# A change to a kernel

A Trainium2 kernel in Tile for eight cores. Each change is traced through the code before it is run; then its result is given, and at the end why.

## The inputs

From the reference program:

~~~python
kernel_name = 'mk_seq_preln_d2_jaxref_r8_dfd815'
~~~

The reference program's inputs, by name, type and shape, before any split over the cores:

~~~text
L0_attn_x: bfloat16 [1, 2048, 128]
L0_attn_Wq: bfloat16 [16, 128]
L0_attn_bq: bfloat16 [16]
L0_attn_Wk: bfloat16 [16, 128]
L0_attn_bk: bfloat16 [16]
L0_attn_Wv: bfloat16 [128, 128]
L0_attn_bv: bfloat16 [128]
L0_attn_gamma: bfloat16 [1]
L0_ffn_gate_w: bfloat16 [128, 64]
L0_ffn_gate_bias: bfloat16 [64]
L0_ffn_all_gate_proj: bfloat16 [64, 128, 96]
L0_ffn_all_up_proj: bfloat16 [64, 128, 96]
L0_ffn_all_down_proj: bfloat16 [64, 96, 128]
L0_ffn_sh_gate: bfloat16 [128, 192]
L0_ffn_sh_up: bfloat16 [128, 192]
L0_ffn_sh_down: bfloat16 [192, 128]
L1_attn_W_off: bfloat16 [128, 64]
L1_attn_b_off: bfloat16 [64]
L1_attn_W_attn: bfloat16 [128, 32]
L1_attn_b_attn: bfloat16 [32]
L1_attn_W_out: bfloat16 [128, 128]
L1_attn_b_out: bfloat16 [128]
L1_ffn_gate_w: bfloat16 [8, 128]
L1_ffn_gate_up_proj: bfloat16 [8, 1024, 128]
L1_ffn_down_proj: bfloat16 [8, 128, 512]
~~~

## The kernel

This version passes the check below.

~~~python
import concourse.bass as bass
from concourse import mybir
F32 = mybir.dt.float32
F32R = mybir.dt.float32r
BF16 = mybir.dt.bfloat16
FP16 = mybir.dt.float16
I32 = mybir.dt.int32
AF = mybir.ActivationFunctionType
ALU = mybir.AluOpType
AX = mybir.AxisListType
ET = mybir.EngineType
EPS = 1e-5
def input_shard_spec():
    return {}
def kernel(tc, ins, outs):
    nc = tc.nc
    out = outs[0]
    V, S, T, G = nc.vector, nc.scalar, nc.tensor, nc.gpsimd
    x = ins["L0_attn_x"]
    with (
        tc.sbuf_pool(name="const", bufs=1) as cp,
        tc.sbuf_pool(name="work", bufs=2) as wp,
        tc.sbuf_pool(name="small", bufs=2) as sp,
        tc.psum_pool(name="ps", bufs=1) as pp,
        tc.manual_schedule(engines={ET.PE, ET.Activation, ET.DVE, ET.Pool, ET.SP}),
    ):
        def big(shape=None):
            return pp.tile(shape or [128, 2, 512], F32, tag="big", bufs=3, name="big")
        def sm(shape, dt=F32):
            return pp.tile(shape, dt, tag="sm", bufs=2, name="sm")
        S.preload_act_table_set("natural_log_exp_and_others")
        pid = S.partition_id()
        xT = cp.tile([128, 1, 2048], BF16, name="xT")
        nc.sync.dma_start_transpose(xT[:], x[0, :, :])
        xo = cp.tile([128, 2, 128], BF16, name="xo")
        S.dma_start(out=xo[:], in_=x[0, bass.ds(pid * 256, 256), :].rearrange("(a p) d -> p a d", p=128))
        wqk = cp.tile([16, 2, 128], BF16, name="wqk")
        nc.sync.dma_start(out=wqk[:, 1, :], in_=ins["L0_attn_Wk"][:, :])
        nc.sync.dma_start(out=wqk[:, 0, :], in_=ins["L0_attn_Wq"][:, :])
        bqk = cp.tile([16, 2], BF16, name="bqk")
        nc.sync.dma_start(out=bqk[:, 1:2], in_=ins["L0_attn_bk"][:].unsqueeze(1))
        nc.sync.dma_start(out=bqk[:, 0:1], in_=ins["L0_attn_bq"][:].unsqueeze(1))
        wv = cp.tile([128, 128], BF16, name="wv")
        S.dma_start(out=wv[:], in_=ins["L0_attn_Wv"][:, :])
        oneb = cp.tile([128, 128], BF16, name="oneb")
        V.memset(oneb[:], 1.0)
        pw = sm([128, 128])
        for _ in range(33):
            T.matmul(pw[:], oneb[:], oneb[:], start=True, stop=True)
        ones32 = cp.tile([128, 128], F32, name="ones32")
        G.memset(ones32[:], 1.0)
        id32 = cp.tile([128, 128], F32, name="id32")
        G.affine_select(id32[:], ones32[:], [[-1, 128]], ALU.is_equal, 0.0, base=0, channel_multiplier=1)
        wT = cp.tile([128, 2, 4, 32], BF16, name="wT")
        G.memset(wT[:], 0.0)
        rep = cp.tile([16, 4, 32], BF16, name="rep")
        G.memset(rep[:], 0.0)
        kz = cp.tile([128, 4, 512], BF16, name="kz")
        G.memset(kz[:], 0.0)
        Va = cp.tile([128, 16, 8, 17], BF16, name="Va")
        G.memset(Va[:, :, :, 16:17], 1.0)
        bvb = cp.tile([128, 128], BF16, name="bvb")
        G.dma_start(out=bvb[:], in_=ins["L0_attn_bv"][:].partition_broadcast(128))
        gam = cp.tile([128, 1], BF16, name="gam")
        G.dma_start(out=gam[:], in_=ins["L0_attn_gamma"][:].partition_broadcast(128))
        gwb = cp.tile([128, 64], BF16, name="gwb")
        G.dma_start(out=gwb[:], in_=ins["L0_ffn_gate_w"][:, :])
        gbb = cp.tile([128, 64], BF16, name="gbb")
        G.dma_start(out=gbb[:], in_=ins["L0_ffn_gate_bias"][:].partition_broadcast(128))
        onec = cp.tile([128, 128], BF16, name="onec")
        V.memset(onec[:], 1.0 / 128)
        epst = cp.tile([128, 1], F32, name="epst")
        V.memset(epst[:], EPS)
        neg4 = cp.tile([1, 128], BF16, name="neg4")
        V.memset(neg4[:], -4.0)
        cmat = cp.tile([128, 128], BF16, name="cmat")
        V.tensor_scalar(cmat[:], id32[:], -1.0 / 128, None, ALU.add)
        idb = cp.tile([128, 128], BF16, name="idb")
        V.tensor_copy(idb[:], id32[:])
        V.tensor_copy(rep[:, :, 0:16], id32[0:16, 0:16].unsqueeze(1).broadcast_to([16, 4, 16]))
        idh = cp.tile([128, 128], FP16, name="idh")
        V.tensor_scalar(idh[:], id32[:], 4.0, None, ALU.mult)
        hmask = cp.tile([128, 8], F32, name="hmask")
        V.tensor_reduce(hmask[:], id32[:].rearrange("p (c a b) -> p a c b", c=4, b=2)[:, 0:8], AX.XY, ALU.add)
        sq = wp.tile([128, 2048], BF16, name="sq", tag="A", bufs=1)
        sqo = cp.tile([128, 256], BF16, name="sqo")
        xoT = cp.tile([128, 256], BF16, name="xoT")
        wqkc = cp.tile([16, 2, 128], BF16, name="wqkc")
        xcs = [sm([128, 512]), sm([128, 512]), big(), big()]
        bo = big()
        for c in range(4):
            xc = xcs[c][:] if c < 2 else xcs[c][:, 0, :]
            T.matmul(xc, cmat[:], xT[:, 0, c * 512:(c + 1) * 512], start=True, stop=True)
            S.activation(sq[:, c * 512:(c + 1) * 512], xc, AF.Square)
        pt = sm([128, 256], BF16)
        for hf in range(2):
            T.transpose(pt[:, hf * 128:(hf + 1) * 128], xo[:, hf, :], idb[:])
        V.tensor_copy(xoT[:], pt[:])
        T.matmul(bo[:, 0, 0:256], cmat[:], xoT[:], start=True, stop=True)
        S.activation(sqo[:], bo[:, 0, 0:256], AF.Square)
        kv = big()
        sc = 0.2 / 2 ** 0.5
        ws = sp.tile([16, 2], F32, name="ws")
        V.tensor_reduce(ws[:], wqk[:], AX.X, ALU.add)
        V.tensor_scalar(ws[:], ws[:], 1.0 / 128, None, ALU.mult)
        V.tensor_scalar(wqkc[:, 0, :], wqk[:, 0, :], ws[:, 0:1], sc, ALU.subtract, ALU.mult)
        V.tensor_scalar(wqkc[:, 1, :], wqk[:, 1, :], ws[:, 1:2], None, ALU.subtract)
        pt = sm([128, 2, 16], BF16)
        T.transpose(pt[:, 0, :], wqkc[:, 0, :], idb[0:16, 0:16])
        T.transpose(pt[:, 1, :], wqkc[:, 1, :], idb[0:16, 0:16])
        V.tensor_copy(wT[:, :, :, 0:16], pt[:].unsqueeze(2).broadcast_to([128, 2, 4, 16]))
        pb = sm([128, 2])
        T.matmul(pb[:], rep[:].rearrange("p a b -> p (a b)"), bqk[:], start=True, stop=True)
        bqk32 = cp.tile([128, 2], F32, name="bqk32")
        V.tensor_scalar(bqk32[:, 0:1], pb[:, 0:1], sc, None, ALU.mult)
        V.tensor_copy(bqk32[:, 1:2], pb[:, 1:2])
        for c in range(4):
            T.matmul(kv[32 * c:32 * c + 32, 0, :], onec[:, 0:32], sq[:, c * 512:(c + 1) * 512], start=True, stop=True, tile_position=(0, 32 * c))
        for c in range(4):
            T.matmul(kv[32 * c:32 * c + 32, 1, :], wT[:, 1, 0, :], xT[:, 0, c * 512:(c + 1) * 512], start=True, stop=True, tile_position=(0, 32 * c))
        lnk = wp.tile([128, 512], F32, name="lnk", tag="hid", bufs=4)
        S.activation(lnk[:], kv[:, 0, :], AF.Ln, bias=epst[:])
        S.activation(lnk[:], lnk[:], AF.Exp, scale=-0.5)
        bo2 = sm([128, 256])
        T.matmul(bo2[:], onec[:], sqo[:], start=True, stop=True)
        T.matmul(bo[:, 1, 0:256], wT[:, 0].rearrange("p a b -> p (a b)"), xoT[:], start=True, stop=True)
        lno = wp.tile([128, 256], F32, name="lno", tag="hid", bufs=4)
        S.activation(lno[:], bo2[:], AF.Ln, bias=epst[:])
        S.activation(lno[:], lno[:], AF.Exp, scale=-0.5)
        kf = wp.tile([128, 512], F32, name="kf", tag="hid", bufs=4)
        V.tensor_tensor(kf[:], kv[:, 1, :], lnk[:], ALU.mult)
        for c in range(4):
            rs = slice(32 * c, 32 * c + 16)
            if c in (1, 3):
                S.activation(kz[rs, c, :], kf[rs, :], AF.Identity, bias=bqk32[rs, 1:2])
            else:
                V.tensor_scalar(kz[rs, c, :], kf[rs, :], bqk32[rs, 1:2], None, ALU.add)
        qf = wp.tile([128, 256], F32, name="qf", tag="hid", bufs=4)
        V.tensor_tensor(qf[:], bo[:, 1, 0:256], lno[:], ALU.mult)
        qT = cp.tile([128, 256], BF16, name="qT")
        V.tensor_scalar(qT[:], qf[:], bqk32[:, 0:1], None, ALU.add)
        qz = cp.tile([128, 8, 256], BF16, name="qz")
        for h in range(8):
            V.tensor_scalar(qz[:, h, 0:128], qT[:, 0:128], hmask[:, h:h + 1], None, ALU.mult)
        Cq = cp.tile([128, 8, 256], BF16, name="Cq")
        PATH_A = {0, 1, 2}
        tiles = [(hf, nt) for hf in range(2) for nt in range(16)]
        st_ = {}
        def score(i):
            hf, nt = tiles[i]
            s = big()
            st_[i] = [s, None, None]
            c, j = divmod(nt, 4)
            for b in range(2):
                T.matmul(s[:, b, :], kz[:, c, j * 128:(j + 1) * 128], qz[:, 4 * b:4 * b + 4, hf * 128:(hf + 1) * 128], start=True, stop=True)
        def relu(i):
            hf, nt = tiles[i]
            s = st_[i][0]
            r = wp.tile([128, 2, 512], FP16, name="relu", tag="t2k", bufs=3)
            st_[i][1] = r
            if i in PATH_A:
                S.activation(r[:], s[:], AF.Relu)
            else:
                V.scalar_tensor_tensor(r[:].rearrange("p a (h m) -> p (a h) m", m=128), s[:].rearrange("p a (h m) -> p (a h) m", m=128), 0.0, Cq[:, :, hf * 128:(hf + 1) * 128], ALU.max, ALU.subtract)
        def pre():
            for i in range(3):
                score(i)
            for i in range(3):
                relu(i)
        kab = sp.tile([128, 1], F32, name="kab")
        V.tensor_reduce(kab[:], kf[:], AX.X, ALU.max, apply_absolute_value=True)
        qa = cp.tile([16, 256], BF16, name="qa")
        V.scalar_tensor_tensor(qa[:], qT[0:16], -1.0, qT[0:16], ALU.mult, ALU.max)
        bka = sp.tile([16, 1], F32, name="bka")
        V.scalar_tensor_tensor(bka[:], bqk32[0:16, 1:2], -1.0, bqk32[0:16, 1:2], ALU.mult, ALU.max)
        pre()
        pk = sm([1, 128])
        T.transpose(pk[:], kab[:], id32[:])
        kr = sp.tile([1, 32], F32, name="kr")
        V.tensor_reduce(kr[:], pk[:].rearrange("p (c r) -> p r c", c=4), AX.X, ALU.max)
        pk2 = sm([16, 1])
        T.matmul(pk2[:], kr[:, 0:16], ones32[0:1, 0:1], start=True, stop=True)
        kmx = sp.tile([16, 1], F32, name="kmx")
        V.tensor_scalar(kmx[:], pk2[:], bka[:], 1.25 * 1.02, ALU.add, ALU.mult)
        hk = cp.tile([16, 8, 128], BF16, name="hk")
        V.tensor_scalar(hk[:], hmask[0:16, :].unsqueeze(2).broadcast_to([16, 8, 128]), kmx[:], None, ALU.mult)
        def shift(hf):
            ms = slice(hf * 128, (hf + 1) * 128)
            for k in range(2):
                b = sm([128, 4, 128])
                for h in range(4):
                    T.matmul(b[:, h, :], hk[:, 4 * k + h, :], qa[:, ms], start=(h == 0), stop=(h == 3), skip_group_check=True)
                V.tensor_scalar(Cq[:, 4 * k:4 * k + 4, ms], b[:], -18.75, 13.0, ALU.add, ALU.max)
                yield
        def q_second():
            for h in range(8):
                V.tensor_scalar(qz[:, h, 128:256], qT[:, 128:256], hmask[:, h:h + 1], None, ALU.mult)
                if h % 2:
                    yield
        wvc = cp.tile([128, 128], BF16, name="wvc")
        wvT = cp.tile([128, 128], BF16, name="wvT")
        wvs = sp.tile([128, 1], F32, name="wvs")
        rc = cp.tile([128, 16], F32, name="rc")
        def values_prep():
            V.tensor_reduce(wvs[:], wv[:], AX.X, ALU.add)
            V.tensor_scalar(wvs[:], wvs[:], 1.0 / 128, None, ALU.mult)
            V.tensor_scalar(wvc[:], wv[:], wvs[:], None, ALU.subtract)
            pt = sm([128, 128], BF16)
            T.transpose(pt[:], wvc[:], idb[:])
            V.tensor_copy(wvT[:], pt[:])
            pv = sm([128, 16])
            for j in range(16):
                T.matmul(pv[:, j:j + 1], sq[:, j * 128:(j + 1) * 128], onec[:, 0:1], start=(j == 0), stop=(j == 15), skip_group_check=True)
            S.activation(rc[:], pv[:], AF.Ln, bias=epst[:])
            S.activation(rc[:], rc[:], AF.Exp, scale=-0.5)
        def values(c):
            vr = sm([128, 4, 8, 16])
            for j in range(4):
                n = c * 4 + j
                T.matmul(vr[:, j].rearrange("p a b -> p (a b)"), xT[:, 0, n * 128:(n + 1) * 128], wvT[:], start=(j == 0), stop=(j == 3), skip_group_check=True)
            V.tensor_tensor(Va[:, c * 4:(c + 1) * 4, :, 0:16], vr[:], rc[:, c * 4:(c + 1) * 4].unsqueeze(2).unsqueeze(3).broadcast_to([128, 4, 8, 16]), ALU.mult)
        Wg = cp.tile([128, 6144], BF16, name="Wg")
        Wu = cp.tile([128, 6144], BF16, name="Wu")
        Wd = cp.tile([128, 48, 128], BF16, name="Wd")
        shg = cp.tile([128, 192], BF16, name="shg")
        shu = cp.tile([128, 192], BF16, name="shu")
        shd = cp.tile([96, 2, 128], BF16, name="shd")
        def weight_loads():
            q = nc.sync
            q.dma_start(out=shg[:], in_=ins["L0_ffn_sh_gate"][:, :])
            q.dma_start(out=shu[:], in_=ins["L0_ffn_sh_up"][:, :])
            q.dma_start(out=shd[:], in_=ins["L0_ffn_sh_down"][:, :].rearrange("(a p) d -> p a d", a=2))
            q.dma_start(out=Wg[:].rearrange("p (e h) -> p e h", h=96), in_=ins["L0_ffn_all_gate_proj"][:, :, :].rearrange("e d h -> d e h"))
            q.dma_start(out=Wu[:].rearrange("p (e h) -> p e h", h=96), in_=ins["L0_ffn_all_up_proj"][:, :, :].rearrange("e d h -> d e h"))
            q.dma_start(out=Wd[:], in_=ins["L0_ffn_all_down_proj"][:, :, :].rearrange("e h d -> (e h) d").rearrange("(p c) d -> p c d", c=48))
        gup = cp.tile([128, 1, 8192], BF16, name="gup")
        dnT = cp.tile([128, 4, 1024], BF16, name="dnT")
        woff = cp.tile([128, 64], BF16, name="woff")
        wat = cp.tile([128, 32], BF16, name="wat")
        boff = cp.tile([1, 96], BF16, name="boff")
        wout = cp.tile([128, 128], BF16, name="wout")
        bout = cp.tile([1, 128], BF16, name="bout")
        gw1 = cp.tile([8, 128], BF16, name="gw1")
        wcat = cp.tile([128, 64], F32, name="wcat")
        bcat = cp.tile([1, 64], F32, name="bcat")
        bout32 = cp.tile([1, 128], F32R, name="bout32")
        one32r = cp.tile([1, 128], F32R, name="one32r")
        g1T = cp.tile([128, 8], F32, name="g1T")
        wsum = cp.tile([1, 128], F32, name="wsum")
        iota16 = cp.tile([128, 16, 32], BF16, name="iota16")
        iota8 = cp.tile([128, 8, 32], BF16, name="iota8")
        gam32 = cp.tile([128, 1], F32, name="gam32")
        gw32 = cp.tile([128, 64], F32, name="gw32")
        def late_loads():
            q = nc.sync
            q.dma_start(out=woff[:], in_=ins["L1_attn_W_off"][:, :])
            q.dma_start(out=wat[:], in_=ins["L1_attn_W_attn"][:, :])
            q.dma_start(out=boff[:, 0:64], in_=ins["L1_attn_b_off"][:].unsqueeze(0))
            q.dma_start(out=boff[:, 64:96], in_=ins["L1_attn_b_attn"][:].unsqueeze(0))
            q.dma_start(out=wout[:], in_=ins["L1_attn_W_out"][:, :])
            q.dma_start(out=bout[:], in_=ins["L1_attn_b_out"][:].unsqueeze(0))
            q.dma_start(out=gw1[:], in_=ins["L1_ffn_gate_w"][:, :])
            q.dma_start_transpose(gup[:], ins["L1_ffn_gate_up_proj"][:, :, :].rearrange("e i d -> (e i) d"))
            q.dma_start_transpose(dnT[:], ins["L1_ffn_down_proj"][:, :, :].rearrange("e d i -> (e d) i"))
            G.tensor_copy(wcat[:, 0:32], woff[:].rearrange("p (a b) -> p a b", b=2)[:, :, 0])
            G.tensor_copy(wcat[:, 32:64], wat[:])
            G.tensor_copy(bcat[:, 0:32], boff[:, 0:64].rearrange("p (a b) -> p a b", b=2)[:, :, 0])
            G.tensor_copy(bcat[:, 32:64], boff[:, 64:96])
            G.tensor_copy(bout32[:], bout[:])
            G.tensor_copy(one32r[:], ones32[0:1, :])
            G.iota(iota16[:], [[1, 16], [0, 32]], base=0, channel_multiplier=0, allow_small_or_imprecise_dtypes=True)
            G.iota(iota8[:], [[1, 8], [0, 32]], base=0, channel_multiplier=0, allow_small_or_imprecise_dtypes=True)
        def late_consts():
            p = sm([1, 128])
            T.matmul(p[:], oneb[:, 0:1], wout[:], start=True, stop=True)
            V.tensor_copy(wsum[:], p[:])
            yield
            p2 = sm([128, 8], BF16)
            T.transpose(p2[:], gw1[:], idb[0:8, 0:8])
            V.tensor_copy(g1T[:], p2[:])
            yield
        base = cp.tile([128, 2, 128], F32, name="base")
        def residual():
            G.tensor_copy(gam32[:], gam[:])
            G.tensor_copy(gw32[:], gwb[:])
            for hf in range(2):
                st = sp.tile([128, 6], F32, name="bst")
                V.bn_stats(st[:], xo[:, hf, :])
                mv = sp.tile([128, 2], F32, name="mv")
                V.bn_aggr(mv[:], st[:])
                r = sp.tile([128, 1], F32, name="r")
                S.activation(r[:], mv[:, 1:2], AF.Ln, bias=epst[:])
                S.activation(r[:], r[:], AF.Exp, scale=-0.5)
                yield
                t = sp.tile([128, 128], F32, name="xn")
                V.tensor_scalar(t[:], xo[:, hf, :], mv[:, 0:1], r[:], ALU.subtract, ALU.mult)
                V.tensor_tensor(t[:], t[:], xo[:, hf, :], ALU.add)
                V.scalar_tensor_tensor(base[:, hf, :], bvb[:], gam32[:], t[:], ALU.mult, ALU.add)
                yield
        def ln_stats(src):
            st = sp.tile([128, 6], F32, name="bst")
            V.bn_stats(st[:], src)
            mv = sp.tile([128, 2], F32, name="mv")
            V.bn_aggr(mv[:], st[:])
            return mv
        def newton(mv, out_):
            a = sp.tile([128, 1], F32, name="nwa")
            V.tensor_scalar(a[:], mv[:, 1:2], EPS, -0.5, ALU.add, ALU.mult)
            yield
            y = out_[:, 0:1]
            iy = y.bitcast(I32)
            V.tensor_scalar(iy, a[:].bitcast(I32), 1, None, ALU.logical_shift_right)
            yield
            V.tensor_scalar(iy, iy, -1, 0x5F3759DF + 0x3FC00000, ALU.mult, ALU.add)
            yield
            t = sp.tile([128, 1], F32, name="nwt")
            for _ in range(3):
                V.scalar_tensor_tensor(t[:], y, a[:], y, ALU.mult, ALU.mult)
                yield
                V.scalar_tensor_tensor(y, t[:], 1.5, y, ALU.add, ALU.mult)
                yield
            V.scalar_tensor_tensor(out_[:, 1:2], mv[:, 0:1], -1.0, y, ALU.mult, ALU.mult)
            yield
        def ln_silu(src, xn):
            st = sp.tile([128, 6], F32, name="bst")
            V.bn_stats(st[:], src)
            yield
            mv = sp.tile([128, 2], F32, name="mv")
            V.bn_aggr(mv[:], st[:])
            yield
            rm = sp.tile([128, 2], F32, name="rm")
            yield from newton(mv, rm)
            S.activation(xn, src, AF.Identity, scale=rm[:, 0:1], bias=rm[:, 1:2])
            yield
        x1 = cp.tile([128, 2, 128], F32, name="x1")
        xn1T = [cp.tile([128, 128], FP16, name=f"xn1T{hf}") for hf in range(2)]
        Mx = cp.tile([128, 2, 128], F32, name="Mx")
        Oacc = {}
        def post(hf, expset):
            O = Oacc[hf]
            rec = sp.tile([128, 8], F32, name="rec")
            V.reciprocal(rec[:], O[:, :, 16])
            yield
            V.tensor_scalar(rec[:], rec[:], gam32[:], None, ALU.mult)
            yield
            t = sp.tile([128, 8, 16], F32, name="ot")
            V.tensor_tensor(t[:], O[:, :, 0:16], rec[:].unsqueeze(2).broadcast_to([128, 8, 16]), ALU.mult)
            yield
            V.tensor_tensor(x1[:, hf, :], t[:].rearrange("p a b -> p (a b)"), base[:, hf, :], ALU.add)
            yield
            xn = sp.tile([128, 128], F32, name="xn")
            if expset:
                mv = ln_stats(x1[:, hf, :])
                yield
                r = sp.tile([128, 1], F32, name="r")
                S.activation(r[:], mv[:, 1:2], AF.Ln, bias=epst[:])
                S.activation(r[:], r[:], AF.Exp, scale=-0.5)
                yield
                V.tensor_scalar(xn[:], x1[:, hf, :], mv[:, 0:1], r[:], ALU.subtract, ALU.mult)
                yield
            else:
                yield from ln_silu(x1[:, hf, :], xn[:])
            pt = sm([128, 128])
            T.transpose(pt[:], xn[:], id32[:])
            yield
            t32 = sp.tile([128, 128], F32, name="t32")
            S.activation(t32[:], pt[:], AF.Copy)
            V.tensor_copy(xn1T[hf][:], pt[:])
            yield
            lg = sm([128, 64])
            T.matmul(lg[:], t32[:], gw32[:], start=True, stop=True)
            yield
            sc_ = sp.tile([128, 64], F32, name="sgs")
            if expset:
                S.activation(sc_[:], lg[:], AF.Exp, scale=-1.0)
                yield
                V.tensor_scalar(sc_[:], sc_[:], 1.0, None, ALU.add)
                yield
                V.reciprocal(sc_[:], sc_[:])
                yield
            else:
                S.activation(sc_[:], lg[:], AF.Tanh, scale=0.5)
                yield
                V.tensor_scalar(sc_[:], sc_[:], 0.5, 0.5, ALU.mult, ALU.add)
                yield
            bi = sp.tile([128, 64], F32, name="sgb")
            V.tensor_tensor(bi[:], sc_[:], gbb[:], ALU.add)
            yield
            m8 = sp.tile([128, 8], F32, name="m8")
            V.max(m8[:], bi[:])
            yield
            mk = sp.tile([128, 64], F32, name="mk")
            ssum = sp.tile([128, 1], F32, name="ssum")
            V.scalar_tensor_tensor(mk[:], bi[:], m8[:, 5:6], sc_[:], ALU.is_ge, ALU.mult, accum_out=ssum[:])
            yield
            V.tensor_scalar(ssum[:], ssum[:], 1e-20, None, ALU.add)
            yield
            V.reciprocal(ssum[:], ssum[:])
            yield
            mk2 = sp.tile([128, 64, 2], F32, name="mk2")
            V.tensor_scalar(mk2[:], mk[:].unsqueeze(2).broadcast_to([128, 64, 2]), ssum[:], 2.5, ALU.mult, ALU.mult)
            yield
            pm = sm([128, 128])
            T.transpose(pm[:], mk2[:].rearrange("p a b -> p (a b)"), id32[:])
            yield
            V.tensor_copy(Mx[:, hf, :], pm[:])
            yield
        def ident(i):
            hf, nt = tiles[i]
            s, r, _ = st_[i]
            for b in range(2):
                T.matmul(s[:, b, :], idh[:], r[:, b, :], start=False, stop=True, skip_group_check=True)
                if i in PATH_A:
                    T.matmul(s[:, b, :], neg4[:], Cq[0:1, 4 * b:4 * b + 4, hf * 128:(hf + 1) * 128], start=False, stop=True, skip_group_check=True)
        def expo(i):
            s = st_[i][0]
            P = wp.tile([128, 8, 128], BF16, name="P", tag="p2k", bufs=3)
            S.activation(P[:].rearrange("p a b -> p (a b)"), s[:].rearrange("p a b -> p (a b)"), AF.Exp)
            st_[i][2] = P
        def av(i):
            hf, nt = tiles[i]
            if nt == 0:
                Oacc[hf] = sm([128, 8, 17])
            P = st_[i][2]
            for h in range(8):
                T.matmul(Oacc[hf][:, h, :], P[:, h, :], Va[:, nt, h, :], start=(nt == 0 and h == 0), stop=(nt == 15), skip_group_check=True)
        late_loads()
        weight_loads()
        side = []
        def pump(n=1):
            for _ in range(n):
                while side:
                    try:
                        next(side[0])
                        break
                    except StopIteration:
                        side.pop(0)
        for _ in shift(0):
            pass
        values_prep()
        values(0)
        side += [residual(), late_consts(), q_second(), shift(1)]
        for i in range(33):
            if i < 32:
                ident(i)
                expo(i)
            if 3 <= i + 2 < 32:
                score(i + 2)
            if i >= 1:
                av(i - 1)
            if 3 <= i + 2 < 32:
                relu(i + 2)
            if i in (1, 4, 7):
                values({1: 1, 4: 2, 7: 3}[i])
            if i == 16:
                side.append(post(0, True))
            pump(2 if i > 1 else 0)
        pump(100)
        x2 = cp.tile([128, 2, 128], F32, name="x2")
        x3 = cp.tile([128, 2, 128], F32, name="x3")
        ob = cp.tile([128, 2, 128], BF16, name="ob")
        x0row = cp.tile([1, 128], F32, name="x0row")
        x0all = cp.tile([1, 8, 128], F32, name="x0all")
        R = cp.tile([128, 128], F32R, name="R")
        facc = {}
        l1out = {}
        def gu0(hf, g):
            b = big([128, 2, 4, 128])
            n, rows = (4, 128) if g else (2, 96)
            for j in range(n):
                for s, W, Wsh in ((0, Wg, shg), (1, Wu, shu)):
                    lhs = W[:].rearrange("p (r c) -> p c r", c=48)[:, (g - 1) * 4 + j, :] if g else Wsh[:, j * 96:(j + 1) * 96]
                    T.matmul(b[0:rows, s, j, :], lhs, xn1T[hf][:], start=(j == 0), stop=(j == n - 1), skip_group_check=True)
            return b
        POOL_G = {1, 3, 5, 6, 8, 10, 11}
        def mid0(hf, g, b):
            n, rows = (4, 128) if g else (2, 96)
            t = wp.tile([128, 4, 128], F32, name="silu", tag="t2k", bufs=3)
            S.activation(t[0:rows, 0:n], b[0:rows, 0, 0:n], AF.Silu)
            h = wp.tile([128, 4, 128], FP16, name="hid", tag="hid", bufs=4)
            if g == 0:
                V.tensor_tensor(h[0:rows, 0:n], b[0:rows, 1, 0:n], t[0:rows, 0:n], ALU.mult)
            else:
                v = wp.tile([128, 4, 128], F32, name="vv", tag="p2k", bufs=3)
                V.tensor_tensor(v[:], b[:, 1], t[:], ALU.mult)
                pump(rate[0])
                eng = G if g in POOL_G else V
                eng.tensor_tensor(h[:], v[:], Mx[:, hf, :].unsqueeze(1).broadcast_to([128, 4, 128]), ALU.mult)
            return h
        def dn0(hf, g, h):
            n, rows = (4, 128) if g else (2, 96)
            if g == 0:
                facc[hf] = sm([128, 128])
            for j in range(n):
                rhs = Wd[:, (g - 1) * 4 + j, :] if g else shd[:, j, :]
                T.matmul(facc[hf][:], h[0:rows, j, :], rhs, start=(g == 0 and j == 0), stop=(g == 12 and j == n - 1), skip_group_check=True)
            if g == 12:
                V.tensor_tensor(x2[:, hf, :], x1[:, hf, :], facc[hf][:], ALU.add)
        def gu1(hf, e):
            b = big([128, 2, 4, 128])
            tb = l1out[hf][0]
            for s in range(2):
                for j in range(4):
                    c0 = e * 1024 + s * 512 + j * 128
                    T.matmul(b[:, s, j, :], gup[:, 0, c0:c0 + 128], tb[:], start=(j == 0), stop=(j == 3), skip_group_check=True)
            return b
        def mid1(hf, e, b):
            t = wp.tile([128, 4, 128], F32, name="silu", tag="t2k", bufs=3)
            S.activation(t[:], b[:, 0], AF.Silu)
            h = wp.tile([128, 4, 128], FP16, name="hid1", tag="hid", bufs=4)
            V.tensor_tensor(h[:], b[:, 1], t[:], ALU.mult)
            return h
        def dn1(hf, e, h):
            if e % 4 == 0:
                facc[hf] = sm([128, 4, 128])
            a = facc[hf]
            for j in range(4):
                T.matmul(a[:, e % 4, :], h[:, j, :], dnT[:, j, e * 128:(e + 1) * 128], start=(e % 4 == 0 and j == 0), stop=(e % 4 == 3 and j == 3), skip_group_check=True)
            if e % 4 == 3:
                cb = l1out[hf][1]
                for k in range(4):
                    ee = e - 3 + k
                    res = x3[:, hf, :] if ee == 0 else facc[("r", hf)]
                    nres = ob[:, hf, :] if ee == 7 else sp.tile([128, 128], F32, name="res")[:]
                    V.scalar_tensor_tensor(nres, a[:, k, :], cb[:, ee:ee + 1], res, ALU.mult, ALU.add)
                    facc[("r", hf)] = nres
        rate = [1]
        def stream(groups, gu, mid, dn, lag, hook):
            n = len(groups)
            bs, hs = {}, {}
            for k in range(min(2, n)):
                bs[k] = gu(*groups[k])
            for k in range(n + lag):
                if k < n:
                    hs[k] = mid(*groups[k], bs.pop(k))
                    if k + 2 < n:
                        bs[k + 2] = gu(*groups[k + 2])
                if k >= lag:
                    dn(*groups[k - lag], hs.pop(k - lag))
                hook(k)
        ccx = {}
        def l1_chain(hf):
            xn = sp.tile([128, 128], F32, name="xn")
            yield from ln_silu(x2[:, hf, :], xn[:])
            if hf == 0:
                V.tensor_copy(x0row[:], xn[0:1, :])
                with tc.collective(replica_groups=[list(range(8))], shared_outs=[x0all[:]], sems=1) as cc:
                    (recv,) = cc.sems
                    cc.remote_dma_broadcast_einops(x0all[:], x0row[:], remote_sem=recv, repeat="R p f -> S p R f")
                    cc.wait_inc(recv, 16, acquire=[x0all[:]])
            pt = sm([128, 128])
            T.transpose(pt[:], xn[:], id32[:])
            yield
            t32 = sp.tile([128, 128], F32, name="t32")
            S.activation(t32[:], pt[:], AF.Copy)
            yield
            z = sm([128, 64])
            T.matmul(z[:], t32[:], wcat[:], start=True, stop=False)
            T.matmul(z[:], ones32[0:1, :], bcat[:], start=False, stop=True)
            yield
            off = sp.tile([128, 32], F32, name="off")
            V.tensor_scalar(off[:], z[:, 0:32], -128.0, 127.0, ALU.max, ALU.min)
            lgt = sp.tile([128, 32], F32, name="lgt")
            V.tensor_copy(lgt[:], z[:, 32:64])
            lg = lgt[:].rearrange("p (h q) -> p h q", q=4)
            a = sp.tile([128, 32], F32, name="ia")
            V.scalar_tensor_tensor(a[:], off[:], -1.0, off[:], ALU.mult, ALU.max)
            yield
            mx = sp.tile([128, 8], F32, name="mx")
            V.tensor_reduce(mx[:], lg, AX.X, ALU.max)
            ii = sp.tile([128, 32], I32, name="ii")
            V.tensor_copy(ii[:], a[:])
            yield
            d = sp.tile([128, 8, 4], F32, name="dd")
            V.tensor_tensor(d[:], lg, mx[:].unsqueeze(2).broadcast_to([128, 8, 4]), ALU.subtract)
            gt = sp.tile([128, 32], F32, name="gt")
            V.tensor_tensor(gt[:], ii[:], a[:], ALU.is_gt)
            yield
            th = sp.tile([128, 8, 4], F32, name="th")
            S.activation(th[:], d[:], AF.Tanh, scale=0.5)
            sg = sp.tile([128, 32], F32, name="sg")
            V.tensor_scalar(sg[:], off[:], 0.0, -2.0, ALU.is_lt, ALU.mult)
            fl = sp.tile([128, 32], F32, name="fl")
            V.tensor_tensor(fl[:], ii[:], gt[:], ALU.subtract)
            yield
            V.scalar_tensor_tensor(ii[:], sg[:], 1.0, fl[:], ALU.add, ALU.mult)
            de = sp.tile([128, 8, 4], F32, name="de")
            V.tensor_scalar(de[:], th[:], -1.0, 1.0, ALU.mult, ALU.add)
            yield
            ih = sp.tile([128, 32], I32, name="ih")
            V.tensor_scalar(ih[:], ii[:], 120, 3, ALU.bitwise_and, ALU.logical_shift_right)
            V.reciprocal(de[:], de[:])
            V.tensor_scalar(ii[:], ii[:], 7, None, ALU.bitwise_and)
            yield
            fh = sp.tile([128, 32], BF16, name="fh")
            V.tensor_copy(fh[:], ih[:])
            V.scalar_tensor_tensor(d[:], th[:], 1.0, de[:], ALU.add, ALU.mult)
            flb = sp.tile([128, 32], BF16, name="flb")
            V.tensor_copy(flb[:], ii[:])
            yield
            V.tensor_reduce(mx[:], d[:], AX.X, ALU.add)
            H = wp.tile([128, 16, 32], FP16, name="H16", bufs=1)
            V.tensor_tensor(H[:], iota16[:], fh[:].unsqueeze(1).broadcast_to([128, 16, 32]), ALU.is_equal)
            V.reciprocal(mx[:], mx[:])
            L = wp.tile([128, 8, 32], FP16, name="L8", bufs=1)
            V.tensor_tensor(L[:], iota8[:], flb[:].unsqueeze(1).broadcast_to([128, 8, 32]), ALU.is_equal)
            yield
            w = sp.tile([128, 32], FP16, name="wsm")
            V.tensor_tensor(w[:].rearrange("p (h q) -> p h q", q=4), d[:], mx[:].unsqueeze(2).broadcast_to([128, 8, 4]), ALU.mult)
            yield
            V.tensor_tensor(H[:], H[:], w[:].unsqueeze(1).broadcast_to([128, 16, 32]), ALU.mult)
            yield
            A = wp.tile([128, 128, 32], FP16, name="A", tag="A", bufs=1)
            A4 = A[:].rearrange("p (a b) j -> p a b j", b=8)
            pA = sm([128, 128])
            for q in range(4):
                V.tensor_tensor(A4[:, 4 * q:4 * q + 4], H[:, 4 * q:4 * q + 4].unsqueeze(2).broadcast_to([128, 4, 8, 32]), L[:].unsqueeze(1).broadcast_to([128, 4, 8, 32]), ALU.mult)
                yield
            for j in range(32):
                T.matmul(pA[:], A[:, :, j], idb[:], start=(j == 0), stop=(j == 31))
                if j % 16 == 15:
                    yield
            AT = sp.tile([128, 128], F32R, name="AT")
            V.tensor_copy(AT[:], pA[:])
            yield
            if hf == 0:
                p = sm([128, 128])
                T.matmul(p[:], x0all[0:1, 0, :], wsum[:], start=True, stop=True)
                yield
                V.tensor_copy(R[:], p[:])
                yield
            p = sm([128, 128])
            T.matmul(p[:], AT[:], R[:], start=True, stop=False)
            T.matmul(p[:], one32r[:], bout32[:], start=False, stop=True)
            yield
            V.tensor_tensor(x3[:, hf, :], x2[:, hf, :], p[:], ALU.add)
            yield
            xn = sp.tile([128, 128], F32, name="xn")
            yield from ln_silu(x3[:, hf, :], xn[:])
            pt = sm([128, 128])
            T.transpose(pt[:], xn[:], id32[:])
            yield
            t32 = sp.tile([128, 128], F32, name="t32")
            S.activation(t32[:], pt[:], AF.Copy)
            tb = sp.tile([128, 128], FP16, name="xn3T")
            V.tensor_copy(tb[:], pt[:])
            l1out[hf] = (tb, None)
            yield
            lg = sm([128, 8])
            T.matmul(lg[:], t32[:], g1T[:], start=True, stop=True)
            yield
            l = sp.tile([128, 8], F32, name="l8")
            V.tensor_copy(l[:], lg[:])
            yield
            m8 = sp.tile([128, 8], F32, name="m8")
            V.max(m8[:], l[:])
            yield
            b = sp.tile([128, 1], F32, name="b1")
            V.tensor_tensor(b[:], m8[:, 0:1], m8[:, 1:2], ALU.add)
            yield
            V.tensor_scalar(b[:], b[:], -0.5, None, ALU.mult)
            yield
            th = sp.tile([128, 8], F32, name="th8")
            S.activation(th[:], l[:], AF.Tanh, bias=b[:])
            yield
            V.tensor_scalar(th[:], th[:], 0.5, 0.5, ALU.mult, ALU.add)
            yield
            cb = sp.tile([128, 8], F32, name="cb")
            V.scalar_tensor_tensor(cb[:], l[:], m8[:, 1:2], th[:], ALU.is_ge, ALU.mult)
            l1out[hf] = (tb, cb)
            yield
        S.preload_act_table_set("silu_and_others")
        def hook(k):
            pump(rate[0])
        side.append(post(1, False))
        rate[0] = 2
        stream([(0, g) for g in range(13)], gu0, mid0, dn0, 3, hook)
        pump(200)
        side.append(l1_chain(0))
        rate[0] = 3
        stream([(1, g) for g in range(13)], gu0, mid0, dn0, 3, hook)
        pump(200)
        side.append(l1_chain(1))
        rate[0] = 6
        stream([(0, e) for e in range(8)], gu1, mid1, dn1, 2, hook)
        pump(200)
        rate[0] = 0
        stream([(1, e) for e in range(8)], gu1, mid1, dn1, 2, hook)
        oall = cp.tile([128, 8, 2, 128], BF16, name="oall")
        with tc.collective(replica_groups=[list(range(8))], shared_outs=[oall[:]], sems=1) as cc:
            (recv,) = cc.sems
            cc.remote_dma_broadcast_einops(oall[:], ob[:], remote_sem=recv, repeat="R p a f -> S p R a f")
            cc.wait_inc(recv, 16, acquire=[oall[:]])
        nc.sync.dma_start(out=out[0, :, :].rearrange("(r a p) d -> p r a d", r=8, p=128), in_=oall[:])
~~~

## The check

Each version is built for the chip and then run in the instruction-level simulator with its race detector on. The run must end, and the outputs must be finite and agree with the reference within bounds. A version can fail by a data race, a semaphore race, a deadlock, NaN or inf, wrong values, a read of memory that it has not written, or a refusal by the build. The simulator fills memory that was never written with NaN and refuses most reads of bytes that still belong to an earlier tile. Tile gives a tile its slot at its first write; tiles of one tag take their slots in the order in which the code first writes them, while other ready work may be reordered; a deadlock over slots is found when the kernel is built. The race detector takes semaphore waits and drains, with what follows from them, as order. Queue order serves between TensorE's matmuls and transposes, except in the row-tile case below; on another engine it does not order a compute instruction's write after an earlier compute instruction's read, whatever the distance. It also counts as data races, when nothing orders them, two engines on one PSUM bank and 32-partition quadrant, reads included; two matmuls from different row tiles of one tiling mode into one bank and quadrant; and two Pool instructions in which different Q7 cores both read or both write the same 16 partitions, the cores being counted from each operand's start partition. A wait on an engine's compute instruction covers its earlier compute instructions. Most reads of SBUF or PSUM bytes last written under another tensor's name are refused, padding included.

## Change 1, to the kernel above

~~~diff
--- before.py
+++ after.py
@@ -44,9 +44,11 @@
         S.dma_start(out=wv[:], in_=ins["L0_attn_Wv"][:, :])
         oneb = cp.tile([128, 128], BF16, name="oneb")
         V.memset(oneb[:], 1.0)
-        pw = sm([128, 128])
-        for _ in range(33):
-            T.matmul(pw[:], oneb[:], oneb[:], start=True, stop=True)
+        pw = pp.tile([128, 2, 512], F32, tag="big", bufs=3, name="pw")
+        def warm(n):
+            for _ in range(n):
+                T.matmul(pw[:, 0, 0:128], oneb[:], oneb[:], start=True, stop=True)
+        warm(33)
         ones32 = cp.tile([128, 128], F32, name="ones32")
         G.memset(ones32[:], 1.0)
         id32 = cp.tile([128, 128], F32, name="id32")
@@ -55,6 +57,8 @@
         G.memset(wT[:], 0.0)
         rep = cp.tile([16, 4, 32], BF16, name="rep")
         G.memset(rep[:], 0.0)
+        neg4 = cp.tile([128, 128], BF16, name="neg4")
+        G.memset(neg4[:], 0.0)
         kz = cp.tile([128, 4, 512], BF16, name="kz")
         G.memset(kz[:], 0.0)
         Va = cp.tile([128, 16, 8, 17], BF16, name="Va")
@@ -67,12 +71,12 @@
         G.dma_start(out=gwb[:], in_=ins["L0_ffn_gate_w"][:, :])
         gbb = cp.tile([128, 64], BF16, name="gbb")
         G.dma_start(out=gbb[:], in_=ins["L0_ffn_gate_bias"][:].partition_broadcast(128))
+        gam32 = cp.tile([128, 1], F32, name="gam32")
+        gw32 = cp.tile([128, 64], F32, name="gw32")
         onec = cp.tile([128, 128], BF16, name="onec")
         V.memset(onec[:], 1.0 / 128)
         epst = cp.tile([128, 1], F32, name="epst")
         V.memset(epst[:], EPS)
-        neg4 = cp.tile([1, 128], BF16, name="neg4")
-        V.memset(neg4[:], -4.0)
         cmat = cp.tile([128, 128], BF16, name="cmat")
         V.tensor_scalar(cmat[:], id32[:], -1.0 / 128, None, ALU.add)
         idb = cp.tile([128, 128], BF16, name="idb")
@@ -82,66 +86,85 @@
         V.tensor_scalar(idh[:], id32[:], 4.0, None, ALU.mult)
         hmask = cp.tile([128, 8], F32, name="hmask")
         V.tensor_reduce(hmask[:], id32[:].rearrange("p (c a b) -> p a c b", c=4, b=2)[:, 0:8], AX.XY, ALU.add)
+        hmB = cp.tile([128, 8, 128], BF16, name="hmB")
+        V.tensor_copy(hmB[:], hmask[:].unsqueeze(2).broadcast_to([128, 8, 128]))
+        V.memset(neg4[0:1, :], -4.0)
+        sc = 0.2 / 2 ** 0.5
+        wqkc = cp.tile([16, 2, 128], BF16, name="wqkc")
+        ws = sp.tile([16, 2], F32, name="ws")
+        V.tensor_reduce(ws[:], wqk[:], AX.X, ALU.add)
+        V.tensor_scalar(ws[:], ws[:], 1.0 / 128, None, ALU.mult)
+        V.tensor_scalar(wqkc[:, 1, :], wqk[:, 1, :], ws[:, 1:2], None, ALU.subtract)
+        V.tensor_scalar(wqkc[:, 0, :], wqk[:, 0, :], ws[:, 0:1], sc, ALU.subtract, ALU.mult)
         sq = wp.tile([128, 2048], BF16, name="sq", tag="A", bufs=1)
         sqo = cp.tile([128, 256], BF16, name="sqo")
         xoT = cp.tile([128, 256], BF16, name="xoT")
-        wqkc = cp.tile([16, 2, 128], BF16, name="wqkc")
         xcs = [sm([128, 512]), sm([128, 512]), big(), big()]
-        bo = big()
         for c in range(4):
             xc = xcs[c][:] if c < 2 else xcs[c][:, 0, :]
             T.matmul(xc, cmat[:], xT[:, 0, c * 512:(c + 1) * 512], start=True, stop=True)
             S.activation(sq[:, c * 512:(c + 1) * 512], xc, AF.Square)
-        pt = sm([128, 256], BF16)
+        pt = pp.tile([128, 256], BF16, tag="sm", bufs=2, name="pto")
         for hf in range(2):
             T.transpose(pt[:, hf * 128:(hf + 1) * 128], xo[:, hf, :], idb[:])
         V.tensor_copy(xoT[:], pt[:])
-        T.matmul(bo[:, 0, 0:256], cmat[:], xoT[:], start=True, stop=True)
-        S.activation(sqo[:], bo[:, 0, 0:256], AF.Square)
-        kv = big()
-        sc = 0.2 / 2 ** 0.5
-        ws = sp.tile([16, 2], F32, name="ws")
-        V.tensor_reduce(ws[:], wqk[:], AX.X, ALU.add)
-        V.tensor_scalar(ws[:], ws[:], 1.0 / 128, None, ALU.mult)
-        V.tensor_scalar(wqkc[:, 0, :], wqk[:, 0, :], ws[:, 0:1], sc, ALU.subtract, ALU.mult)
-        V.tensor_scalar(wqkc[:, 1, :], wqk[:, 1, :], ws[:, 1:2], None, ALU.subtract)
+        bo = sm([128, 512])
+        T.matmul(bo[:, 0:256], cmat[:], xoT[:], start=True, stop=True)
+        S.activation(sqo[:], bo[:, 0:256], AF.Square)
+        kvv = big()
+        for c in range(4):
+            T.matmul(kvv[32 * c:32 * c + 32, 0, :], onec[:, 0:32], sq[:, c * 512:(c + 1) * 512], start=True, stop=True, tile_position=(0, 32 * c))
+        lnk = wp.tile([128, 512], F32, name="lnk", tag="hid", bufs=4)
+        S.activation(lnk[:], kvv[:, 0, :], AF.Ln, bias=epst[:])
+        S.activation(lnk[:], lnk[:], AF.Exp, scale=-0.5)
         pt = sm([128, 2, 16], BF16)
         T.transpose(pt[:, 0, :], wqkc[:, 0, :], idb[0:16, 0:16])
         T.transpose(pt[:, 1, :], wqkc[:, 1, :], idb[0:16, 0:16])
         V.tensor_copy(wT[:, :, :, 0:16], pt[:].unsqueeze(2).broadcast_to([128, 2, 4, 16]))
-        pb = sm([128, 2])
-        T.matmul(pb[:], rep[:].rearrange("p a b -> p (a b)"), bqk[:], start=True, stop=True)
+        kv = sm([128, 512])
+        for c in range(4):
+            T.matmul(kv[32 * c:32 * c + 32, :], wT[:, 1, 0, :], xT[:, 0, c * 512:(c + 1) * 512], start=True, stop=True, tile_position=(0, 32 * c))
+        bo2 = big()
+        T.matmul(bo2[:, 0, 0:256], onec[:], sqo[:], start=True, stop=True)
+        T.matmul(bo2[:, 0, 256:512], wT[:, 0].rearrange("p a b -> p (a b)"), xoT[:], start=True, stop=True)
+        lno = wp.tile([128, 256], F32, name="lno", tag="hid", bufs=4)
+        S.activation(lno[:], bo2[:, 0, 0:256], AF.Ln, bias=epst[:])
+        S.activation(lno[:], lno[:], AF.Exp, scale=-0.5)
+        pv = sm([128, 32])
+        T.matmul(pv[:, 24:26], rep[:].rearrange("p a b -> p (a b)"), bqk[:], start=True, stop=False, skip_group_check=True)
+        for j in range(16):
+            T.matmul(pv[:, j:j + 1], sq[:, j * 128:(j + 1) * 128], onec[:, 0:1], start=False, stop=False, skip_group_check=True)
+        for j in range(2):
+            T.matmul(pv[:, 16 + j:17 + j], sqo[:, j * 128:(j + 1) * 128], onec[:, 0:1], start=False, stop=False, skip_group_check=True)
+            T.matmul(pv[:, 18 + j:19 + j], xoT[:, j * 128:(j + 1) * 128], onec[:, 0:1], start=False, stop=(j == 1), skip_group_check=True)
+        rc = cp.tile([128, 18], F32, name="rc")
+        S.activation(rc[:], pv[:, 0:18], AF.Ln, bias=epst[:])
+        S.activation(rc[:], rc[:], AF.Exp, scale=-0.5)
+        warm(24)
         bqk32 = cp.tile([128, 2], F32, name="bqk32")
-        V.tensor_scalar(bqk32[:, 0:1], pb[:, 0:1], sc, None, ALU.mult)
-        V.tensor_copy(bqk32[:, 1:2], pb[:, 1:2])
-        for c in range(4):
-            T.matmul(kv[32 * c:32 * c + 32, 0, :], onec[:, 0:32], sq[:, c * 512:(c + 1) * 512], start=True, stop=True, tile_position=(0, 32 * c))
-        for c in range(4):
-            T.matmul(kv[32 * c:32 * c + 32, 1, :], wT[:, 1, 0, :], xT[:, 0, c * 512:(c + 1) * 512], start=True, stop=True, tile_position=(0, 32 * c))
-        lnk = wp.tile([128, 512], F32, name="lnk", tag="hid", bufs=4)
-        S.activation(lnk[:], kv[:, 0, :], AF.Ln, bias=epst[:])
-        S.activation(lnk[:], lnk[:], AF.Exp, scale=-0.5)
-        bo2 = sm([128, 256])
-        T.matmul(bo2[:], onec[:], sqo[:], start=True, stop=True)
-        T.matmul(bo[:, 1, 0:256], wT[:, 0].rearrange("p a b -> p (a b)"), xoT[:], start=True, stop=True)
-        lno = wp.tile([128, 256], F32, name="lno", tag="hid", bufs=4)
-        S.activation(lno[:], bo2[:], AF.Ln, bias=epst[:])
-        S.activation(lno[:], lno[:], AF.Exp, scale=-0.5)
+        V.tensor_scalar(bqk32[:, 0:1], pv[:, 24:25], sc, None, ALU.mult)
+        V.tensor_copy(bqk32[:, 1:2], pv[:, 25:26])
+        mo = cp.tile([128, 2], F32, name="mo")
+        V.tensor_copy(mo[:], pv[:, 18:20])
         kf = wp.tile([128, 512], F32, name="kf", tag="hid", bufs=4)
-        V.tensor_tensor(kf[:], kv[:, 1, :], lnk[:], ALU.mult)
-        for c in range(4):
+        V.tensor_tensor(kf[:], kv[:], lnk[:], ALU.mult)
+        def kzw(c, act):
             rs = slice(32 * c, 32 * c + 16)
-            if c in (1, 3):
+            if act:
                 S.activation(kz[rs, c, :], kf[rs, :], AF.Identity, bias=bqk32[rs, 1:2])
             else:
                 V.tensor_scalar(kz[rs, c, :], kf[rs, :], bqk32[rs, 1:2], None, ALU.add)
+        kzw(0, False)
+        kzw(1, True)
         qf = wp.tile([128, 256], F32, name="qf", tag="hid", bufs=4)
-        V.tensor_tensor(qf[:], bo[:, 1, 0:256], lno[:], ALU.mult)
+        V.tensor_tensor(qf[:], bo2[:, 0, 256:512], lno[:], ALU.mult)
         qT = cp.tile([128, 256], BF16, name="qT")
         V.tensor_scalar(qT[:], qf[:], bqk32[:, 0:1], None, ALU.add)
         qz = cp.tile([128, 8, 256], BF16, name="qz")
-        for h in range(8):
-            V.tensor_scalar(qz[:, h, 0:128], qT[:, 0:128], hmask[:, h:h + 1], None, ALU.mult)
+        def q_blocks(hf):
+            ms = slice(hf * 128, (hf + 1) * 128)
+            V.tensor_tensor(qz[:, :, ms], hmB[:], qT[:, ms].unsqueeze(1).broadcast_to([128, 8, 128]), ALU.mult)
+        q_blocks(0)
         Cq = cp.tile([128, 8, 256], BF16, name="Cq")
         PATH_A = {0, 1, 2}
         tiles = [(hf, nt) for hf in range(2) for nt in range(16)]
@@ -162,18 +185,19 @@
                 S.activation(r[:], s[:], AF.Relu)
             else:
                 V.scalar_tensor_tensor(r[:].rearrange("p a (h m) -> p (a h) m", m=128), s[:].rearrange("p a (h m) -> p (a h) m", m=128), 0.0, Cq[:, :, hf * 128:(hf + 1) * 128], ALU.max, ALU.subtract)
-        def pre():
-            for i in range(3):
-                score(i)
-            for i in range(3):
-                relu(i)
+        for i in range(3):
+            score(i)
+        warm(12)
+        for i in range(3):
+            relu(i)
         kab = sp.tile([128, 1], F32, name="kab")
         V.tensor_reduce(kab[:], kf[:], AX.X, ALU.max, apply_absolute_value=True)
+        kzw(2, False)
+        kzw(3, False)
         qa = cp.tile([16, 256], BF16, name="qa")
         V.scalar_tensor_tensor(qa[:], qT[0:16], -1.0, qT[0:16], ALU.mult, ALU.max)
         bka = sp.tile([16, 1], F32, name="bka")
         V.scalar_tensor_tensor(bka[:], bqk32[0:16, 1:2], -1.0, bqk32[0:16, 1:2], ALU.mult, ALU.max)
-        pre()
         pk = sm([1, 128])
         T.transpose(pk[:], kab[:], id32[:])
         kr = sp.tile([1, 32], F32, name="kr")
@@ -183,42 +207,37 @@
         kmx = sp.tile([16, 1], F32, name="kmx")
         V.tensor_scalar(kmx[:], pk2[:], bka[:], 1.25 * 1.02, ALU.add, ALU.mult)
         hk = cp.tile([16, 8, 128], BF16, name="hk")
-        V.tensor_scalar(hk[:], hmask[0:16, :].unsqueeze(2).broadcast_to([16, 8, 128]), kmx[:], None, ALU.mult)
+        V.tensor_scalar(hk[:], hmB[0:16], kmx[:], None, ALU.mult)
         def shift(hf):
             ms = slice(hf * 128, (hf + 1) * 128)
             for k in range(2):
                 b = sm([128, 4, 128])
                 for h in range(4):
                     T.matmul(b[:, h, :], hk[:, 4 * k + h, :], qa[:, ms], start=(h == 0), stop=(h == 3), skip_group_check=True)
+                yield
                 V.tensor_scalar(Cq[:, 4 * k:4 * k + 4, ms], b[:], -18.75, 13.0, ALU.add, ALU.max)
                 yield
         def q_second():
-            for h in range(8):
-                V.tensor_scalar(qz[:, h, 128:256], qT[:, 128:256], hmask[:, h:h + 1], None, ALU.mult)
-                if h % 2:
-                    yield
+            q_blocks(1)
+            yield
+        for _ in shift(0):
+            pass
         wvc = cp.tile([128, 128], BF16, name="wvc")
         wvT = cp.tile([128, 128], BF16, name="wvT")
         wvs = sp.tile([128, 1], F32, name="wvs")
-        rc = cp.tile([128, 16], F32, name="rc")
-        def values_prep():
-            V.tensor_reduce(wvs[:], wv[:], AX.X, ALU.add)
-            V.tensor_scalar(wvs[:], wvs[:], 1.0 / 128, None, ALU.mult)
-            V.tensor_scalar(wvc[:], wv[:], wvs[:], None, ALU.subtract)
-            pt = sm([128, 128], BF16)
-            T.transpose(pt[:], wvc[:], idb[:])
-            V.tensor_copy(wvT[:], pt[:])
-            pv = sm([128, 16])
-            for j in range(16):
-                T.matmul(pv[:, j:j + 1], sq[:, j * 128:(j + 1) * 128], onec[:, 0:1], start=(j == 0), stop=(j == 15), skip_group_check=True)
-            S.activation(rc[:], pv[:], AF.Ln, bias=epst[:])
-            S.activation(rc[:], rc[:], AF.Exp, scale=-0.5)
+        V.tensor_reduce(wvs[:], wv[:], AX.X, ALU.add)
+        V.tensor_scalar(wvs[:], wvs[:], 1.0 / 128, None, ALU.mult)
+        V.tensor_scalar(wvc[:], wv[:], wvs[:], None, ALU.subtract)
         def values(c):
             vr = sm([128, 4, 8, 16])
             for j in range(4):
                 n = c * 4 + j
                 T.matmul(vr[:, j].rearrange("p a b -> p (a b)"), xT[:, 0, n * 128:(n + 1) * 128], wvT[:], start=(j == 0), stop=(j == 3), skip_group_check=True)
             V.tensor_tensor(Va[:, c * 4:(c + 1) * 4, :, 0:16], vr[:], rc[:, c * 4:(c + 1) * 4].unsqueeze(2).unsqueeze(3).broadcast_to([128, 4, 8, 16]), ALU.mult)
+        def wv_prep():
+            pt = sm([128, 128], BF16)
+            T.transpose(pt[:], wvc[:], idb[:])
+            V.tensor_copy(wvT[:], pt[:])
         Wg = cp.tile([128, 6144], BF16, name="Wg")
         Wu = cp.tile([128, 6144], BF16, name="Wu")
         Wd = cp.tile([128, 48, 128], BF16, name="Wd")
@@ -249,8 +268,6 @@
         wsum = cp.tile([1, 128], F32, name="wsum")
         iota16 = cp.tile([128, 16, 32], BF16, name="iota16")
         iota8 = cp.tile([128, 8, 32], BF16, name="iota8")
-        gam32 = cp.tile([128, 1], F32, name="gam32")
-        gw32 = cp.tile([128, 64], F32, name="gw32")
         def late_loads():
             q = nc.sync
             q.dma_start(out=woff[:], in_=ins["L1_attn_W_off"][:, :])
@@ -284,17 +301,11 @@
             G.tensor_copy(gam32[:], gam[:])
             G.tensor_copy(gw32[:], gwb[:])
             for hf in range(2):
-                st = sp.tile([128, 6], F32, name="bst")
-                V.bn_stats(st[:], xo[:, hf, :])
-                mv = sp.tile([128, 2], F32, name="mv")
-                V.bn_aggr(mv[:], st[:])
-                r = sp.tile([128, 1], F32, name="r")
-                S.activation(r[:], mv[:, 1:2], AF.Ln, bias=epst[:])
-                S.activation(r[:], r[:], AF.Exp, scale=-0.5)
-                yield
                 t = sp.tile([128, 128], F32, name="xn")
-                V.tensor_scalar(t[:], xo[:, hf, :], mv[:, 0:1], r[:], ALU.subtract, ALU.mult)
-                V.tensor_tensor(t[:], t[:], xo[:, hf, :], ALU.add)
+                V.tensor_scalar(t[:], xo[:, hf, :], mo[:, hf:hf + 1], rc[:, 16 + hf:17 + hf], ALU.subtract, ALU.mult)
+                yield
+                G.tensor_tensor(t[:], t[:], xo[:, hf, :], ALU.add)
+                yield
                 V.scalar_tensor_tensor(base[:, hf, :], bvb[:], gam32[:], t[:], ALU.mult, ALU.add)
                 yield
         def ln_stats(src):
@@ -411,7 +422,7 @@
             for b in range(2):
                 T.matmul(s[:, b, :], idh[:], r[:, b, :], start=False, stop=True, skip_group_check=True)
                 if i in PATH_A:
-                    T.matmul(s[:, b, :], neg4[:], Cq[0:1, 4 * b:4 * b + 4, hf * 128:(hf + 1) * 128], start=False, stop=True, skip_group_check=True)
+                    T.matmul(s[:, b, :], neg4[:], Cq[:, 4 * b:4 * b + 4, hf * 128:(hf + 1) * 128], start=False, stop=True, skip_group_check=True)
         def expo(i):
             s = st_[i][0]
             P = wp.tile([128, 8, 128], BF16, name="P", tag="p2k", bufs=3)
@@ -435,27 +446,26 @@
                         break
                     except StopIteration:
                         side.pop(0)
-        for _ in shift(0):
-            pass
-        values_prep()
-        values(0)
-        side += [residual(), late_consts(), q_second(), shift(1)]
+        side += [q_second(), shift(1), residual(), late_consts()]
         for i in range(33):
             if i < 32:
                 ident(i)
                 expo(i)
+            if i == 0:
+                wv_prep()
+                values(0)
             if 3 <= i + 2 < 32:
                 score(i + 2)
+                relu(i + 2)
             if i >= 1:
                 av(i - 1)
-            if 3 <= i + 2 < 32:
-                relu(i + 2)
-            if i in (1, 4, 7):
-                values({1: 1, 4: 2, 7: 3}[i])
-            if i == 16:
+            if i in (2, 5, 9):
+                values({2: 1, 5: 2, 9: 3}[i])
+            elif i == 16:
                 side.append(post(0, True))
-            pump(2 if i > 1 else 0)
-        pump(100)
+            elif i > 6:
+                pump(1 if i < 16 else 2)
+        pump(200)
         x2 = cp.tile([128, 2, 128], F32, name="x2")
         x3 = cp.tile([128, 2, 128], F32, name="x3")
         ob = cp.tile([128, 2, 128], BF16, name="ob")
~~~

### Trace

1. The diff, in order.
 - `pw` moves from tag `sm` to tag `big` (`bufs=3`, two PSUM banks per slot). A helper `warm(n)` writes it from three places: `warm(33)`, `warm(24)`, `warm(12)`.
 - `neg4` grows to [128,128], zeroed by Pool, with row 0 set to -4 by DVE. `gam32` and `gw32` are declared earlier.
 - `hmB` is new (bf16, [128,8,128]). The `wqkc` computation moves up.
 - `bo` becomes `sm`. `kvv` (`big`) holds the variance, `kv` (`sm`) the keys, and `bo2` (`big`) the query products.
 - `pv` (`sm`, 32 columns) gathers the statistics and the bias products; `rc` widens to 18 columns; `mo` is new.
 - `kzw` writes `kz` in two stages, and `q_blocks` replaces the per-head loop.
 - `pre()` becomes three scores, `warm(12)`, three relus. `shift` gains a `yield` between its matmuls and its DVE read.
 - Value preparation moves to i = 0 of the loop. `residual` uses `mo`, `rc` and Pool. The `neg4` matmul contracts over 128 rows.
 - The schedule of `values` and `pump` changes.

2. Masks and `neg4`. `G.memset(neg4[:], 0.0)` precedes `V.memset(neg4[0:1, :], -4.0)` under the same tensor name, so Tile records that write-after-write. The new matmul reads all partitions of `Cq`. `shift(0)` fills 128 rows for columns 0:128, and only tiles 0..2 (hf = 0) use this path. Rows 1..127 are multiplied by zero and are finite after the `ALU.max` with 13.0, so the product is still -4 times row 0. This closes.

3. `pv` accumulation. Does the single `start=True` at columns 24:26 harm the other columns? The Trainium skill's PSUM page says the first matmul of a group clears the written bits of the whole bank over its quadrants, and later matmuls overwrite where the bit is clear. Columns 0..15, 16..17 and 18..19 are each written once after that clear. The reads are 0:18, 18:20 and 24:26; columns 20..23 are not read. The widest output covers 128 partitions. The values are right: `sqo` against 1/128 gives the variance and `xoT` against 1/128 gives the mean.

4. Keys in stages. Tiles 0, 1, 2 have c = 0, so `score(0..2)` reads only `kz[:, 0, :]`, written by `kzw(0, False)`. Blocks 2 and 3 are written before the main loop; c = 2 is first scored at tile 8. This closes.

5. Tag `big` up to the scores. First writes come in this order: `pw`, `xcs[2]`, `xcs[3]`, `kvv`, `bo2`, s0, s1, s2. With slots X, Y, Z: `pw` takes X at `warm(33)`, `xcs[2]` Y, `xcs[3]` Z. After their Square reads, `kvv` takes Y and `bo2` takes Z. `kvv` is released by the Ln read, and `bo2` by the `lno` Ln and the `qf` multiply. Then s0 takes Y and s1 takes Z.

6. Where does s2 get its slot? The lines are:
`for i in range(3): score(i)`
`warm(12)`
`for i in range(3): relu(i)`
The third score is s2's first write, so it needs a free slot. A tile is released only after all its accesses, and `warm(12)` still writes `pw`, so X is held. s0 and s1 are held too: their last reads are `expo(0)` and `expo(1)`, which follow `ident(0)` and `ident(1)`. Four tiles are live against three slots.

7. Can `warm(12)` run ahead? It needs only `oneb`, so its data would allow it. But `tc.manual_schedule(engines={ET.PE, ET.Activation, ET.DVE, ET.Pool, ET.SP})` names TensorE, and its evident meaning is that TensorE keeps the code's order. Then `score(2)` waits for `pw`'s release, which follows twelve matmuls standing behind `score(2)` on the same queue. Releasing s0 instead needs `ident(0)`, later still on that queue. The wait has no exit. If the scheduler did reorder `warm(12)`, this place alone would escape, so the rest is checked too.

8. Tag `sm` in setup: `xcs[0]`, `xcs[1]`, `pto`, `bo`, `pt`, `kv`, `pv`, `pk`, `pk2`, then the `shift(0)` tiles. When `pv` is first written, `pt` has had its copy to `wT`, while `kv` is held until `kf`: two live tiles. `pk` follows after `kf` has read `kv`. The two trips of `shift(0)` run to their DVE reads. This closes.

9. Tag `sm` in the main loop. At i = 1, `av(0)` first writes `Oacc[0]`, which keeps one slot until `post(0)` after i = 16. One slot remains.
 - i = 2 and i = 5: `values(1)` and `values(2)` use it and release it in the `Va` multiply.
 - i = 7: `pump(1)` runs `q_blocks(1)` and yields.
 - i = 8: `pump(1)` exhausts `q_second` and enters `shift(1)`. It writes `b` with four matmuls and stops at the new `yield`, before `V.tensor_scalar(Cq[...], b[:], ...)`.
 - i = 9: `values(3)` writes `vr = sm([128, 4, 8, 16])`. Both slots are held, by `Oacc[0]` and `b`.
 - i = 10: only here does `pump` issue the DVE read that releases `b`.

10. Is that a cycle? TensorE's `vr` matmuls wait for `b`'s slot. `b` is released by the i = 10 `tensor_scalar` on DVE, behind the i = 9 `Va` multiply on the same engine. That multiply reads `vr`. With DVE in code order the cycle closes: `vr` waits for `b`, `b` for the `tensor_scalar`, that for the `Va` multiply, and that for `vr`. In the earlier code the `shift` yield came after the read, so `b` was never held across a trip.

11. Remaining places. `shift(1)` would finish at i = 12, before `score(16)` and `relu(16)` at i = 14. `values(2)` at i = 5 precedes `av(8)` at i = 9, and `values(3)` at i = 9 precedes `av(12)` at i = 13. In `residual`, the Pool add uses SBUF operands only (`t` and `xo`), legal for Pool; `mo` and `rc[:, 16:18]` are written in setup. No other fault appears.

12. Weighing. No wrong value or race stands out. Two slot cycles do: `score(2)` against `pw`, met first and dependent on TensorE keeping code order, and `vr` against `b` at i = 9, dependent on DVE keeping code order. Both follow from the manual schedule over all five engines, and slot deadlocks are found when the kernel is built. The forecast is a deadlock at build, first at the third score tile.

Verdict before the run: it deadlocks (chance of passing: 4 in 100).

### Result

The version deadlocked.

~~~text
concourse.bass_interp.DeadlockException: Deadlock detected!
Tile big_321 (needed by I-322, InstMatmult from kernel.py::178) is waiting for a slot of tag 'big' (without tag= or offset=, a tile's tag is its name) of pool 'ps' (bufs=3); all of that tag's slots are held by big_315, big_318, pw_125.
If the tiles on a line above must be live at the same time, raise bufs= for their tag or give some of them another tag.
Core 0, ins I-323, InstMatmult from kernel.py::178 deadlocked waiting for instruction I-322, InstMatmult from kernel.py::178 to start in instruction I-323
Core 0, ins I-324, InstMatmult from kernel.py::50 deadlocked waiting for instruction I-323, InstMatmult from kernel.py::178 to start in instruction I-324
Core 0, ins I-325, InstMatmult from kernel.py::50 deadlocked waiting for instruction I-324, InstMatmult from kernel.py::50 to start in instruction I-325
Core 0, ins I-326, InstMatmult from kernel.py::50 deadlocked waiting for instruction I-325, InstMatmult from kernel.py::50 to start in instruction I-326
Core 0, ins I-332, InstMatmult from kernel.py::50 deadlocked waiting for instruction I-331, InstMatmult from kernel.py::
~~~

## Trying a fix

Steps 6 and 7 found it: big_321 is the third score tile, big_315 and big_318 are the first two, pw_125 is held by warm(12), whose line-50 matmuls stand behind I-322. Step 10's cycle is mended too, and late_consts would meet both sm slots under Oacc at i = 18.

~~~diff
--- before.py
+++ after.py
@@ -188,4 +188,5 @@
         for i in range(3):
             score(i)
+        pw = sm([128, 1, 128])
         warm(12)
         for i in range(3):
@@ -447,5 +448,5 @@
                     except StopIteration:
                         side.pop(0)
-        side += [q_second(), shift(1), residual(), late_consts()]
+        side += [q_second(), shift(1), late_consts(), residual()]
         for i in range(33):
             if i < 32:
@@ -460,6 +461,6 @@
             if i >= 1:
                 av(i - 1)
-            if i in (2, 5, 9):
-                values({2: 1, 5: 2, 9: 3}[i])
+            if i in (2, 5, 7):
+                values({2: 1, 5: 2, 7: 3}[i])
             elif i == 16:
                 side.append(post(0, True))
~~~

pw's big slot frees after warm(24); the new sm tile waits only for earlier reads of pv or kv. values(3) precedes every pump. Pumps from i = 8 run q_blocks, four shift steps by i = 12, and late_consts at 13 and 14, before Oacc[1] at i = 17. residual still precedes post. The PSUM total stays eight banks. The remaining risk is a race or value fault in the regrouped statistics. Chance of passing: 85 in 100.

The patched version passed the check.

The run confirms that the three hunks together pass the check; it does not test the second and third hunks alone, and the patched version was not run on a chip. The patch cures the fault for the check. It keeps every warm-up matmul and the new `yield` in `shift`, and gives up the later place of `values(3)` and `residual()` ahead of `late_consts()`. Another place for `warm(12)` is before the scores.

## Why change 1 failed

A tile keeps its tag's slot until its last access, and under `tc.manual_schedule` TensorE keeps the code's order; the first part is Tile's slot rule, and the message's chain of waits bears out the second. Before the change, `pw` was an `sm` tile used by one loop at the start, and no warm-up followed the scores, so `big` was left to them.

On a chip. The build stops while the instructions are being ordered, so no program exists and nothing reaches a chip.

The trace in hindsight. Steps 6 and 7 decided it. Step 7 rested on reading `tc.manual_schedule` as keeping TensorE's order; the message settles that.

A recount of the code shows that step 11's "No other fault appears" is wrong, and that step 12 counts one slot cycle too few. In the failing version `late_consts()` stands ahead of `post(0, True)` in `side`. The six yields of `residual()` use the pumps at i = 13, 14, 15, both at i = 17 and the first at i = 18, so the second pump at i = 18 writes `p = sm([1, 128])`. By then `Oacc[1]`, first written by `av(16)` at i = 17, and `Oacc[0]` hold both `sm` slots. `Oacc[0]` is released only by the DVE reads of `post(0, True)`, which stand behind `V.tensor_copy(wsum[:], p[:])` on DVE, and that copy waits for `p`. The patched version queues `late_consts()` ahead of `residual()`, so both its tiles are written and read at i = 13 and i = 14, before `Oacc[1]`.

Neither this cycle nor that of steps 9 and 10 was reached by the first run, since the build stopped earlier. The patched version lacks the latter too: `values(3)` runs at i = 7, before the first `pump` of the loop at i = 8, so no `b` is held when `vr` is written.

To carry over. When a scratch tile written by a reusable helper is moved to another tag, count that tag's live tiles at every call up to the helper's last one. Under a manual schedule that names the engine, a later call cannot free a slot for an earlier instruction on that engine.
